# A change to a kernel

A Trainium2 kernel in raw Bass. Each change is traced through the code before it is run; then its result is given, and at the end why.

## The inputs

From the reference program:

~~~python
kernel_name = 'mk_seq_postln_d1_jaxref_r8_15ba76'
_drawn_inputs = setup_inputs
def setup_inputs(seed: int=0):
    np.random.seed(seed)
    _w = jnp.asarray
    def _L0_attn_setup():
        import jax, jax.numpy as jnp
        import numpy as np
        D_MODEL = 256
        N_HEADS = 16
        SEQ_LEN = 256
        BATCH = 2
        BIAS_MAX = 8.0
        def alibi_bias(n_heads, seq_len, dtype):
            pos = jnp.arange(1 - seq_len, 1, dtype=dtype)
            m = jnp.arange(1, n_heads + 1, dtype=dtype) * (BIAS_MAX / n_heads)
            slopes = 1.0 / 2.0 ** m
            return pos[None, :] * slopes[:, None]
        key = jax.random.key(seed)
        k1, k2, k3 = jax.random.split(key, 3)
        s = 1.0 / np.sqrt(D_MODEL)
        x = jax.random.normal(k1, (BATCH, SEQ_LEN, D_MODEL), dtype=jnp.float32)
        Wqkv = jax.random.normal(k2, (3 * D_MODEL, D_MODEL), dtype=jnp.float32) * s
        b_qkv = jnp.zeros((3 * D_MODEL,), dtype=jnp.float32)
        Wout = jax.random.normal(k3, (D_MODEL, D_MODEL), dtype=jnp.float32) * s
        b_out = jnp.zeros((D_MODEL,), dtype=jnp.float32)
        return {'x': x, 'Wqkv': Wqkv, 'b_qkv': b_qkv, 'Wout': Wout, 'b_out': b_out}
    _L0_attn_in = _L0_attn_setup()
    def _L0_ffn_setup():
        import jax, jax.numpy as jnp
        import numpy as np
        TOP_K = 8
        key = jax.random.key(seed)
        k0, k1, k2, k3, k4 = jax.random.split(key, 5)
        B, S, H = (1, 128, 256)
        E, I = (64, 96)
        return {'hidden_states': jax.random.normal(k0, (B, S, H), dtype=jnp.float32), 'gate_w': jax.random.normal(k1, (E, H), dtype=jnp.float32) * 0.02, 'w1': jax.random.normal(k2, (E, H, I), dtype=jnp.float32) * 0.02, 'w3': jax.random.normal(k3, (E, H, I), dtype=jnp.float32) * 0.02, 'w2': jax.random.normal(k4, (E, I, H), dtype=jnp.float32) * 0.02}
    _L0_ffn_in = _L0_ffn_setup()
    _d = {'L0_attn_x': _L0_attn_in['x'], 'L0_attn_Wqkv': _L0_attn_in['Wqkv'], 'L0_attn_b_qkv': _L0_attn_in['b_qkv'], 'L0_attn_Wout': _L0_attn_in['Wout'], 'L0_attn_b_out': _L0_attn_in['b_out'], 'L0_ffn_gate_w': _L0_ffn_in['gate_w'], 'L0_ffn_w1': _L0_ffn_in['w1'], 'L0_ffn_w3': _L0_ffn_in['w3'], 'L0_ffn_w2': _L0_ffn_in['w2']}
    _x0 = _d['L0_attn_x']
    _d['L0_attn_x'] = jax.random.normal(jax.random.fold_in(jax.random.key(seed), 1), (2, 512, 256), dtype=_x0.dtype)
    del _x0
    return _d
def setup_inputs(seed=0):
    import zlib
    import numpy as np
    out = dict(_drawn_inputs(seed))
    spreads = {'L0_attn_b_qkv': (0.0, 0.1), 'L0_attn_b_out': (0.0, 0.1)}
    factors = {'L0_ffn_gate_w': 8.0, 'L0_ffn_w1': 8.0, 'L0_ffn_w3': 8.0, 'L0_ffn_w2': 8.0}
    for name, (base, spread) in spreads.items():
        noise = np.random.default_rng([zlib.crc32(name.encode()), seed]).standard_normal(out[name].shape)
        drawn = base * np.exp(spread * noise) if base else spread * noise
        out[name] = jnp.asarray(drawn.astype(out[name].dtype))
    for name, factor in factors.items():
        out[name] = (out[name] * factor).astype(out[name].dtype)
    return out
~~~

## The kernel

This version passes the check below. Parts that the changes do not touch are left out, as marked.

~~~python
from contextlib import ExitStack
import numpy as np
import concourse.bass as bass
from concourse import mybir
F32 = mybir.dt.float32
BF16 = mybir.dt.bfloat16
F16 = mybir.dt.float16
I32 = mybir.dt.int32
U32 = mybir.dt.uint32
ALU = mybir.AluOpType
ACT = mybir.ActivationFunctionType
AX = mybir.AxisListType
P = 128
NEG = -1.0e30
SLOTS = 3
GR = 4
PRING = 4
NQ = 4
def alibi_rows(heads, seq):
    pos = np.arange(1 - seq, 1, dtype=np.float32)
    m = np.arange(1, heads + 1, dtype=np.float32) * np.float32(8.0 / heads)
    slopes = (np.float32(1.0) / np.float32(2.0) ** m).astype(np.float32)
    bias = slopes[:, None] * pos[None, :]
    rows = np.full((6, heads, seq), 0x3F80, dtype=np.uint16)
    for j in range(3):
        top = bias.view(np.uint32) >> 16
        rows[j] = top
        bias = bias - (top << 16).view(np.float32)
    return rows
def layer(nc, x, w_qkv, b_qkv, w_out, b_out, gate_w, w1, w3, w2, out):
    B, S, D = x.shape
    H, HD = 16, D // 16
    E, _, I = w1.shape
    TOPK = 8
    T = B * S // P
    TB = S // P
    KC = D // P
    G = 4
    UNITS = B * H // G
    NT = E + (B * S * TOPK - E) // P + 1
    ROUNDS = NT + GR
    SURE = B * S * TOPK // P
    EPS = 1e-5
    x_tiles = x.rearrange("b (t p) d -> p (b t) d", p=P)
    out_tiles = out.rearrange("b (t p) d -> (b t) p d", p=P)
    with ExitStack() as ctx:
        def sem(name):
            return ctx.enter_context(nc.semaphore(name))
        def dram(name, shape, dt):
            return nc.dram_tensor(name, shape, dt, kind="Internal").ap()
# ... lines 51 to 55 left out
        def sb(name, shape, dt, c=ctx):
            return c.enter_context(nc.sbuf_tensor(name, shape, dt))
        w13 = sb("w13", [P, E, 2, KC, I], F32)
        X = sb("X", [P, T, D], F32)
# ... lines 60 to 62 left out
        mv = sb("mv", [P, T, 2], F32)
        rstd = sb("rstd", [P, T], F32)
        gateT = sb("gateT", [P, KC, E], F32)
        x1T = sb("x1T", [P, 4, KC, P], F32)
        L = sb("L", [P, T, E], F32)
        Sl = sb("Sl", [P, T, E], F32)
        top8 = sb("top8", [P, T, 8], F32)
        upper = sb("upper", [P, P], BF16)
        onesb = sb("onesb", [P, P], BF16)
        onesf = sb("onesf", [P, E], F32)
        tok_i = sb("tok_i", [P, T], I32)
        tok = sb("tok", [P, T], F32)
        te_row = sb("te_row", [1, ROUNDS], I32)
        used_i = sb("used_i", [1, 1], I32)
        zero = sb("zero", [P, 1, D], F32)
        ids = sb("ids", [P, ROUNDS], U32)
        att = ExitStack()
        Qs = sb("Qs", [102, 4, G, S], BF16, att)
        Ks = sb("Ks", [102, 4, G, S], BF16, att)
        VH = HD + 1
        V = sb("V", [P, T, H * VH + 16], F32, att)
        WoT = sb("WoT", [P, 4, D], F32, att)
        maskA = sb("maskA", [P, P], BF16, att)
        maskB = sb("maskB", [P, P], BF16, att)
        bo = sb("bo", [P, D], F32, att)
        mx = sb("mx", [P, 2, TB, G], F32, att)
        mr = sb("mr", [P, 2, TB, G], F32, att)
        mx3 = sb("mx3", [P, 2, TB, 3, G], BF16, att)
        pro = ExitStack()
        w_raw = sb("w_raw", [P, 6, D], F32, pro)
        WT = sb("WT", [P, KC, 3 * D], F32, pro)
        xT = sb("xT", [P, KC, B * S], F32, pro)
        qk_f = sb("qk_f", [P, 2, S], F32, pro)
        qk_r = sb("qk_r", [P, 2, S], F32, pro)
        qk_p = sb("qk_p", [P, NQ, 3, S], BF16, pro)
        bqk = sb("bqk", [P, 4], F32, pro)
        wo_pad = sb("wo_pad", [P, KC, H * 32], F32, pro)
        bv = Sl[:, 0:D // E, :].rearrange("p a b -> p (a b)")
        wo_raw = L[:, :, :].rearrange("p a b -> p (a b)").rearrange("p (c d) -> p c d", c=KC)
        gate_raw = x1T[0:E, 0, :, :].rearrange("p a b -> p (a b)")
        pro.close()
        PT = sb("PT", [P, PRING, 2, S], F32, att)
        ctxT = sb("ctxT", [P, B, 4, S], F32, att)
        OT = sb("OT", [P, 2, S], F32, att)
        OB = sb("OB", [P, S], F32, att)
        factor = sb("factor", [P, 2, S], F32, att)
        rsum = sb("rsum", [P, S // 32], F32, att)
        mT = sb("mT", [3 * G, 2, S], BF16, att)
        att.close()
        w2s = sb("w2s", [I, E, D], F32)
        Wc = sb("Wc", [P, T, E], F32)
        Mk = sb("Mk", [P, T, E], BF16)
        sl8 = sb("sl8", [P, T, 8], F32)
        slot_u = sb("slot_u", [P, T, 8], U32)
        slot_i = sb("slot_i", [P, T, 8], I32)
        part_i = sb("part_i", [P, 2, T, 8], I32)
        part_h = sb("part_h", [P, 2, T, 8], F16)
        cnt = sb("cnt", [P, 4, E], F32)
# ... lines 121 to 132 left out
        NG = 4
# ... lines 134 to 139 left out
        ps = ctx.enter_context(nc.psum_tensor("ps", [P, 8, 512], F32))
        x_in = [sem(f"x_in{b}") for b in range(B)]
        wqkv_in = sem("wqkv_in"); bias_in = sem("bias_in"); wo_in = sem("wo_in"); rows_in = sem("rows_in")
        consts = sem("consts"); pads = sem("pads")
# ... lines 144 to 149 left out
        mT_ready = sem("mT_ready"); mrow_in = [sem(f"mrow_in{i}") for i in range(4)]
        b_done = sem("b_done"); exp_done = sem("exp_done"); pv_done = sem("pv_done"); ot_ready = sem("ot_ready")
        factor_ready = sem("factor_ready"); ctx_ready = sem("ctx_ready"); proj_ps = sem("proj_ps"); y_ready = sem("y_ready")
        ln_sd = sem("ln_sd"); ln_var = sem("ln_var"); x1_ready = sem("x1_ready"); x1_out = sem("x1_out")
        w13_in = sem("w13_in"); w2_in = sem("w2_in")
        r_xT_ps = sem("r_xT_ps"); r_xT = sem("r_xT"); r_log_ps = sem("r_log_ps"); r_log = sem("r_log")
        mask_ready = sem("mask_ready"); pos_ps = sem("pos_ps"); shifted = sem("shifted"); exps = sem("exps")
        xb_ready = sem("xb_ready"); ohBt_ready = sem("ohBt_ready"); ohA_ready = sem("ohA_ready"); ohB_ready = sem("ohB_ready"); oh_used = sem("oh_used"); te_ready = sem("te_ready"); te_ps = sem("te_ps")
        te_out = sem("te_out"); used_ready = sem("used_ready"); zero_out = sem("zero_out"); tiles_out = sem("tiles_out"); tiles_done = sem("tiles_done"); ids_ready = sem("ids_ready")
        gx_in = [sem(f"gx_in{i}") for i in range(NG)]
        t_ps = sem("t_ps"); gxT_ready = sem("gxT_ready"); gu_ps = sem("gu_ps"); silu_ready = sem("silu_ready")
        a_ready = sem("a_ready"); aT_ps = sem("aT_ps"); aT_ready = sem("aT_ready"); y_ps = sem("y_ps")
        yo_ready = sem("yo_ready"); y_out = [sem(f"y_out{i}") for i in range(4)]
        row_in = [sem(f"row_in{i}") for i in range(8)]
        wk_ready = sem("wk_ready"); rows_used = sem("rows_used"); fin_ready = sem("fin_ready"); out_done = sem("out_done")
        dve_step = sem("dve_step"); pool_step = sem("pool_step")
        jobs = [("wT", 0), ("wT", 1), ("wT", 2)]
        for b in range(B):
# ... lines 168 to 171 left out
        def evacuated(eng, i):
            mine = jobs[i][0] in on_act
            n = sum((j[0] in on_act) == mine for j in jobs[:i + 1])
            eng.wait_ge(act_job if mine else dve_job, n)
        uses = [("A", n) for n in range(16)]
        for u in range(UNITS):
            for n in range(8):
                if u + 2 < UNITS:
                    uses.append(("A", (u + 2) * 8 + n))
                uses.append(("B", u * 8 + n))
        both = len(uses) - 16
        slot_of = {use: n % SLOTS if n < both else n % 2 for n, use in enumerate(uses)}
        def slot_read(eng, use):
            kind, i = use
            eng.wait_ge(max_done if kind == "A" else exp_done, i + 1)
        def slot_free(eng, use):
            before = [v for v in uses[:uses.index(use)] if slot_of[v] == slot_of[use]]
            if before:
                slot_read(eng, before[-1])
        def slot(use):
            return ps[:, 2 * slot_of[use]:2 * slot_of[use] + 2, :]
        def pair_end(t):
            return t - t % 2 + 2
        def router_bank(t):
            return ps[:, 7, t % 2 * 256:t % 2 * 256 + 256] if t < TB else ps[:, 2 + t % TB, 0:256]
        def proj_bank(t):
            bank = 7 if t < TB else 4 + (t - TB) // 2
            return ps[:, bank, t % 2 * D:t % 2 * D + D]
        def expert_rounds(eng, group):
            eng.wait_ge(used_ready, 1)
            used = eng.value_load(used_i[0:1, 0:1], min_val=SURE, max_val=NT - 1)
            with ExitStack() as nest:
                for g in range(ROUNDS // GR):
                    if g > SURE // GR:
                        nest.enter_context(eng.If(used > GR * (g - 1)))
                    group(g)
# ... lines 208 to 210 left out
        def _(sp):
            sp.dma_start(w_raw[:, :, :], w_qkv.rearrange("(r p) d -> p r d", p=P)).then_inc(wqkv_in, 16)
            for b in range(B):
                sp.dma_start(X[:, b * TB:(b + 1) * TB, :], x_tiles[:, b * TB:(b + 1) * TB, :]).then_inc(x_in[b], 16)
            sp.dma_start(bqk[:, :], b_qkv[0:2 * D].rearrange("(c p) -> p c", p=P),
                         allow_slow_non_contiguous=True).then_inc(bias_in, 16)
            sp.dma_start(bv, b_qkv[2 * D:3 * D].partition_broadcast(P)).then_inc(bias_in, 16)
            sp.dma_start(bo[:, :], b_out.partition_broadcast(P)).then_inc(bias_in, 16)
            sp.dma_start(wo_raw, w_out.rearrange("(c p) d -> p c d", p=P)).then_inc(wo_in, 16)
            sp.dma_start(gate_raw, gate_w).then_inc(wo_in, 16)
            sp.dma_start(Ks[96:102, :, :, :], k_rows.rearrange("r (s g) t -> r s g t", s=4)).then_inc(rows_in, 16)
            sp.dma_start(Qs[96:99, :, :, :], k_rows[3:6].rearrange("r (s g) t -> r s g t", s=4)).then_inc(rows_in, 16)
            def write_pieces(r):
                _, b, m = qk_jobs[r]
                for piece, ready in enumerate((part1, part2)):
                    sp.wait_ge(ready, r + 1)
                    sp.dma_start(parts_d[b, m, piece].rearrange("d h t -> h d t"), qk_p[:, r % NQ, piece, :]
                                 ).then_inc(pieces_out[r % NQ], 16)
            def read_stack(u):
                b, g = divmod(u, 4)
                for r in (4 * b + 2 * (g // 2), 4 * b + 2 * (g // 2) + 1):
                    sp.wait_ge(pieces_out[r % NQ], 32 * (r // NQ + 1))
                    sp.wait_ge(third_out[r % NQ], 16 * (r // NQ + 1))
                if u >= 4:
                    sp.wait_ge(b_done, (u - 3) * 8)
                h0 = G * (g % 2)
                both = 1 if u >= 4 else 2
                for dst, m in ((Qs, g // 2), (Ks, 2 + g // 2)):
                    parts = parts_d[b, m, :, :, h0:h0 + both * G, :].rearrange("j d h t -> j d (h t)")
                    for first, n in ((0, 3), (3, 2), (5, 1)):
                        src = parts[0:n] if m >= 2 else parts[3 - n:4 - n].broadcast_to((n, HD, both * G * S))
                        sp.dma_start(dst[first * HD:(first + n) * HD, g:g + both, :, :].rearrange("p g h t -> p (g h t)"), src).then_inc(stack_in[g], 16)
            def load_w13(n):
                e = slice(4 * n, 4 * n + 4)
                for j, w in enumerate((w1, w3)):
                    sp.dma_start(w13[:, e, j, :, :].rearrange("p e c i -> p e (c i)"),
                                 w[e].rearrange("e (p c) i -> p e (c i)", c=KC)).then_inc(w13_in, 16)
            for r in range(len(qk_jobs)):
                write_pieces(r)
                if r in (1, 3):
                    read_stack(r - 1)
            def write_maxima(u):
                sp.wait_ge(mT_ready, u + 1)
                for j in range(3):
                    sp.dma_start(Qs[99 + j:100 + j, u % 4, :, :], mT[G * j:G * j + G, u % 2, :]).then_inc(mrow_in[u % 4], 16)
            write_maxima(0)
            n = 0
            for u in range(UNITS - 1):
                write_maxima(u + 1)
                for k in range(8):
                    if n < E // 4 and k % 2 == 0:
                        sp.wait_ge(b_done, u * 8 + k + 1)
                        load_w13(n)
                        n += 1
                if u < UNITS - 4:
                    read_stack(u + 4)
            sp.wait_ge(consts, 3)
            for t in range(SURE, NT, 8):
                sp.dma_start(y_d[t * P:(t + 8) * P, :].rearrange("(t p) d -> p t d", p=P),
                             zero[:, :, :].broadcast_to((P, 8, D))).then_inc(zero_out, 16)
            sp.wait_ge(x1_ready, T)
            sp.dma_start(x1_d.rearrange("(t p) d -> p t d", p=P), X[:, :, :]).then_inc(x1_out, 16)
            for n in range(8):
                sp.dma_start(w2s[:, 8 * n:8 * n + 8, :], w2[8 * n:8 * n + 8].rearrange("e i d -> i e d")).then_inc(w2_in, 16)
            sp.wait_ge(zero_out, 16 * (NT - SURE) // 8)
            def group(g):
                for t in range(GR * g - 4, GR * g):
                    if g:
                        sp.wait_ge(yo_ready, t + 1)
                        sp.dma_start(y_d[t * P:(t + 1) * P, :], yo[:, t % 4, :]).then_inc(y_out[t % 4], 16)
                for q in y_out:
                    if g:
                        sp.wait_ge(q, 16 * g)
# ... lines 284 to 290 left out
        def _(pool):
            n = 0
            def step(ins):
                nonlocal n
                n += 1
                ins.then_inc(pool_step, 1)
                pool.wait_ge(pool_step, n)
            step(pool.memset(ident[:, :], 1.0))
            step(pool.affine_select(out=ident[:, :], in_=ident[:, :], compare_op=ALU.is_equal, fill=0.0, base=0,
                                    pattern=[[-1, P]], channel_multiplier=1))
            step(pool.memset(wo_pad[:, :, :], 0.0))
            step(pool.memset(zero[:, :, :], 0.0))
            pool.tensor_copy(identb[:, :], ident[:, :]).then_inc(consts, 1)
            step(pool.memset(maskA[:, :], 0.0))
            step(pool.memset(maskB[:, :], 0.0))
            pool.affine_select(out=maskA[:, :], in_=maskA[:, :], compare_op=ALU.is_ge, fill=NEG, base=0,
                               pattern=[[-1, P]], channel_multiplier=1).then_inc(consts, 1)
            pool.affine_select(out=maskB[:, :], in_=maskB[:, :], compare_op=ALU.is_ge, fill=NEG, base=0,
                               pattern=[[1, P]], channel_multiplier=-1).then_inc(consts, 1)
            pool.memset(V[:, :, :], 1.0).then_inc(consts, 1)
            pool.wait_ge(wo_in, 32)
            pool.tensor_copy(wo_pad[:, :, :].rearrange("p c (h d) -> p c h d", d=32)[:, :, :, 0:HD],
                             wo_raw.rearrange("p c (h d) -> p c h d", d=HD)).then_inc(pads, 1)
            for r in range(len(qk_jobs)):
                pool.wait_ge(part2, r + 1)
                pool.tensor_tensor(qk_p[:, r % NQ, 2, :], qk_r[:, r % 2, :], qk_p[:, r % NQ, 1, :],
                                   ALU.subtract).then_inc(part3, 1)
                _, b, m = qk_jobs[r]
                pool.wait_ge(part3, r + 1)
                pool.dma_start(parts_d[b, m, 2].rearrange("d h t -> h d t"), qk_p[:, r % NQ, 2, :]
                               ).then_inc(third_out[r % NQ], 16)
            pool.wait_ge(bias_in, 48)
            pool.wait_ge(pe_job, jobs.index(("xT", B - 1, KC - 1)) + 1)
            for t in range(T):
                pool.tensor_tensor(X[:, t, :], X[:, t, :], bo[:, :], ALU.add).then_inc(xb_ready, 1)
            step(pool.memset(upper[:, :], 1.0))
            pool.affine_select(out=upper[:, :], in_=upper[:, :], compare_op=ALU.is_gt, fill=0.0, base=0,
                               pattern=[[1, P]], channel_multiplier=-1).then_inc(consts, 1)
            pool.memset(onesb[:, :], 1.0).then_inc(consts, 1)
            pool.memset(onesf[:, :], 1.0).then_inc(consts, 1)
            pool.iota(tok_i[:, :], pattern=[[P, T]], base=0, channel_multiplier=1).then_inc(pool_step, 1)
            pool.memset(te_row[:, NT:ROUNDS].bitcast(F32), 0.0).then_inc(consts, 1)
            pool.memset(ids[:, NT:ROUNDS].bitcast(F32), 0.0).then_inc(consts, 1)
            n += 1
            pool.wait_ge(pool_step, n)
            pool.tensor_copy(tok[:, :], tok_i[:, :]).then_inc(consts, 1)
            def normalise(u):
                b, g = divmod(u, 4)
                pool.wait_ge(factor_ready, u + 1)
                pool.tensor_tensor(ctxT[:, b, g, :], OT[:, u % 2, :], factor[:, u % 2, :], ALU.mult).then_inc(ctx_ready, 1)
# ... lines 341 to 343 left out
            step(pool.iota(iota_i[:, :], pattern=[[1, P], [0, 8]], base=0, channel_multiplier=0))
            pool.tensor_copy(iota_h[:, :, :].rearrange("p r k -> p (r k)"), iota_i[:, :]).then_inc(consts, 1)
            pool.wait_ge(x1_out, 16)
            pool.wait_ge(ids_ready, 1)
            def group(g):
                for i in range(GR * g, GR * g + GR):
                    if i >= NG:
                        pool.wait_ge(t_ps, i + 1 - NG)
                    pool.indirect_dma_start(gx[:, i % NG, :], None, x1_d,
                                            bass.IndirectOffsetOnAxis(ids[:, i:i + 1], 0)).then_inc(gx_in[i % NG], 16)
            expert_rounds(pool, group)
            pool.wait_ge(tiles_out, 1)
            pool.wait_ge(tiles_done, 1)
            for n in range(T * TOPK):
                t, k = divmod(n, TOPK)
# ... lines 359 to 363 left out
        def _(act):
            def job(i):
                kind = jobs[i][0]
                bank = ps[:, i % 8, :]
                act.wait_ge(pe_job, i + 1)
                if kind == "wT":
                    g = jobs[i][1]
                    act.copy(WT[:, :, :].rearrange("p c n -> p (c n)")[:, 512 * g:512 * g + 512], bank).then_inc(act_job, 1)
                elif kind == "woT":
                    g = jobs[i][1]
                    act.copy(WoT[:, :, :].rearrange("p g n -> p (g n)")[:, 512 * g:512 * g + 512], bank).then_inc(act_job, 1)
                else:
                    act.copy(gateT[:, :, :].rearrange("p c e -> p (c e)"), bank[:, 0:KC * E]).then_inc(act_job, 1)
            r = 0
            for i, j in enumerate(jobs):
# ... lines 379 to 389 left out
            def max_rows(u):
                act.wait_ge(mT_ps, u + 1)
                if u >= 2:
                    act.wait_ge(mrow_in[(u - 2) % 4], 48 * ((u - 2) // 4 + 1))
                act.copy(mT[:, u % 2, :], ps[0:3 * G, 7, :]).then_inc(mT_ready, 1)
            def probs(u, kb, hp):
                n = u * 8 + 2 * kb + hp
                act.wait_ge(b_done, n + 1)
                if n >= PRING:
                    act.wait_ge(pv_done, n - PRING + 1)
                N = S - kb * P
                act.activation(PT[:, n % PRING, :, 0:N], slot(("B", n))[:, :, 0:N], ACT.Exp).then_inc(exp_done, 1)
            def heads_out(u):
                act.wait_ge(pv_done, 8 * (u + 1))
                if u >= 2:
                    act.wait_ge(ctx_ready, u - 1)
                act.copy(OT[:, u % 2, :], ps[:, 6, :]).then_inc(ot_ready, 1)
            def deviation(b):
                act.wait_ge(ln_var, b + 1)
                act.activation(rstd[:, b * TB:(b + 1) * TB], rstd[:, b * TB:(b + 1) * TB], ACT.Sqrt).then_inc(ln_sd, 1)
            def token_columns(t):
                act.wait_ge(r_xT_ps, pair_end(t) if t < TB else t + 1)
                if t >= 4:
                    act.wait_ge(r_log_ps, t - 3)
                act.copy(x1T[:, t % 4, :, :].rearrange("p c n -> p (c n)"), router_bank(t)[:, 0:KC * P]).then_inc(r_xT, 1)
            act.wait_ge(pe_job, len(jobs))
            act.wait_ge(part3, len(qk_jobs))
# ... lines 417 to 444 left out
            act.wait_ge(te_ps, 1)
            act.copy(te_row[:, 0:NT], ps[0:1, 6, 0:NT]).then_inc(te_out, 1)
            for t in range(T):
                act.wait_ge(ohB_ready, t + 1)
# ... lines 449 to 453 left out
            act.wait_ge(oh_used, T)
            act.copy(ids[:, 0:NT], ps[:, 7, 0:NT]).then_inc(ids_ready, 1)
            def round_(i):
                if i >= 1:
                    t = i - 1
                    act.wait_ge(gu_ps, t + 1)
                    act.activation(silu[:, t % 2, :], ps[:, 2 + t % 2, 0:I], ACT.Silu).then_inc(silu_ready, 1)
                if i >= 4:
                    t = i - 4
                    act.wait_ge(y_ps, t + 1)
                    if t >= 4:
                        act.wait_ge(y_out[t % 4], 16 * (t // 4))
                    act.copy(yo[:, t % 4, :], ps[:, 6 + t % 2, 0:D]).then_inc(yo_ready, 1)
            def group(g):
                for i in range(GR * g, GR * g + GR):
                    round_(i)
# ... lines 470 to 474 left out
        def _(dve):
            n_step = 0
            def step(ins):
                nonlocal n_step
                n_step += 1
                ins.then_inc(dve_step, 1)
                dve.wait_ge(dve_step, n_step)
            def rest(r):
                dve.wait_ge(part1, r + 1)
                if r >= 2:
                    dve.wait_ge(part3, r - 1)
                dve.tensor_tensor(qk_r[:, r % 2, :], qk_f[:, r % 2, :], qk_p[:, r % NQ, 0, :],
                                  ALU.subtract).then_inc(rest1, 1)
            dve.wait_ge(bias_in, 48)
            r = 0
            for i, j in enumerate(jobs):
# ... lines 491 to 496 left out
                elif j[0] == "qk":
# ... lines 498 to 500 left out
                    dve.tensor_scalar(qk_f[:, r % 2, :], bank, bqk[:, m:m + 1], 0.25 if m < 2 else 1.0,
                                      ALU.add, ALU.mult).then_inc(dve_job, 1)
                    if r >= 1:
                        rest(r - 1)
# ... lines 505 to 507 left out
                elif j[0] == "v":
                    for t in (2 * j[1], 2 * j[1] + 1):
                        if t == 0:
                            dve.wait_ge(consts, 4)
                        ins = dve.tensor_tensor(V[:, t, 0:H * VH].rearrange("p (h d) -> p h d", d=VH)[:, :, 0:HD],
                                                bank[:, (t % 2) * D:(t % 2) * D + D].rearrange("p (h d) -> p h d", d=HD),
                                                bv.rearrange("p (h d) -> p h d", d=HD), ALU.add)
                    ins.then_inc(dve_job, 1)
            def row_max(u, i, hp):
                n = u * 8 + 2 * i + hp
                dve.wait_ge(a_done, n + 1)
                if i == 0 and hp == 0 and u >= 2:
                    dve.wait_ge(mT_ps, u - 1)
                dve.tensor_reduce(mx[:, u % 2, i, 2 * hp:2 * hp + 2], slot(("A", n))[:, :, 0:(i + 1) * P],
                                  AX.X, ALU.max).then_inc(max_done, 1)
            def max_parts(u):
                m, rr, m3 = mx[:, u % 2], mr[:, u % 2], mx3[:, u % 2]
                dve.wait_ge(max_done, 8 * (u + 1))
                step(dve.tensor_scalar(m3[:, :, 0, :], m, -1.0, None, ALU.mult))
                step(dve.scalar_tensor_tensor(out=rr, in0=m, scalar=-1.0, in1=m3[:, :, 0, :], op0=ALU.mult, op1=ALU.subtract))
                step(dve.tensor_copy(m3[:, :, 1, :], rr))
                dve.tensor_tensor(m3[:, :, 2, :], rr, m3[:, :, 1, :], ALU.subtract).then_inc(mx3_ready, 1)
            def invert(u):
                dve.wait_ge(ot_ready, u + 1)
                step(dve.transpose(OB[:, :], OT[:, u % 2, :]))
                step(dve.reciprocal(rsum[:, :], OB[:, :].rearrange("p (n r) -> p n r", r=32)[:, :, HD]))
                if u >= 2:
                    dve.wait_ge(ctx_ready, u - 1)
                dve.transpose(factor[:, u % 2, :].rearrange("p (n r) -> p n r", r=32),
                              rsum[:, :].unsqueeze(2).broadcast_to((P, S // 32, 32))).then_inc(factor_ready, 1)
            def residual(t):
                dve.wait_ge(proj_ps, pair_end(t))
                dve.wait_ge(xb_ready, t + 1)
                dve.tensor_tensor(X[:, t, :], proj_bank(t), X[:, t, :], ALU.add).then_inc(y_ready, 1)
                dve.wait_ge(y_ready, t + 1)
                step(dve.bn_stats(stats[:, t, :], X[:, t, :]))
            def variance(b):
                for t in range(b * TB, (b + 1) * TB):
                    ins = dve.bn_aggr(mv[:, t, :], stats[:, t, :])
                step(ins)
                dve.tensor_scalar(rstd[:, b * TB:(b + 1) * TB], mv[:, b * TB:(b + 1) * TB, 1], EPS, None, ALU.add).then_inc(ln_var, 1)
            def first_norm(b):
                dve.wait_ge(ln_sd, b + 1)
                step(dve.reciprocal(rstd[:, b * TB:(b + 1) * TB], rstd[:, b * TB:(b + 1) * TB]))
                for t in range(b * TB, (b + 1) * TB):
                    dve.tensor_scalar(X[:, t, :], X[:, t, :], mv[:, t, 0:1], rstd[:, t:t + 1],
                                      ALU.subtract, ALU.mult).then_inc(x1_ready, 1)
            def route(t):
                dve.wait_ge(r_log_ps, pair_end(t) if t < TB else t + 1)
                step(dve.tensor_copy(L[:, t, :], router_bank(t)[:, 0:E]))
                step(dve.max(top8[:, t, :], L[:, t, :]))
                dve.match_replace(out=Sl[:, t, :], in_to_replace=top8[:, t, :], in_values=L[:, t, :],
                                  imm_value=-3.0e38).then_inc(r_log, 1)
            for u in range(2):
                for i in range(TB):
                    row_max(u, i, 0)
                    row_max(u, i, 1)
                max_parts(u)
            for u in range(UNITS):
                for i in range(TB):
                    if u + 2 < UNITS:
                        row_max(u + 2, i, 0)
                    if u == UNITS - 2 and i == 1:
                        residual(0)
                        residual(1)
                    if i == 2 and u >= 1:
                        invert(u - 1)
                    if u + 2 < UNITS:
                        row_max(u + 2, i, 1)
                    if u == UNITS - 2 and i == 3:
                        residual(2)
                        residual(3)
                if u + 2 < UNITS:
# ... lines 581 to 584 left out
            for t in range(TB):
                route(t)
            invert(UNITS - 1)
            for t in range(TB, T):
                residual(t)
            variance(1)
            first_norm(1)
            for t in range(TB, T):
                route(t)
            dve.wait_ge(r_log, T)
            dve.tensor_tensor(Mk[:, :, :], Sl[:, :, :], L[:, :, :], ALU.not_equal).then_inc(mask_ready, 1)
            dve.tensor_tensor(Wc[:, :, :], L[:, :, :], top8[:, :, 0:1].broadcast_to((P, T, E)), ALU.subtract).then_inc(shifted, 1)
            dve.wait_ge(pos_ps, 2)
            step(dve.tensor_scalar(cnt_i[:, 0, :], ps[:, 1, 0:E], float(P - 1), None, ALU.add))
            step(dve.tensor_scalar(cnt_i[:, 1, :], cnt_i[:, 0, :], 7, None, ALU.logical_shift_right))
            step(dve.tensor_copy(cnt[:, 0, :], cnt_i[:, 1, :]))
            dve.wait_ge(consts, 11)
            step(dve.tensor_tensor_scan(cnt[:, 1, :], onesf[:, :], cnt[:, 0, :], 0.0, ALU.mult, ALU.add))
            dve.tensor_copy(used_i[:, :], cnt[0:1, 1, E - 1:E]).then_inc(used_ready, 1)
            step(dve.tensor_tensor(cnt[:, 2, :], cnt[:, 1, :], cnt[:, 0, :], ALU.subtract))
            step(dve.tensor_scalar(cnt[:, 3, :], cnt[:, 2, :], float(P), 1.0, ALU.mult, ALU.add))
            step(dve.tensor_scalar(te[:, 0:E], cnt[:, 1, :], tok[:, 0:1], None, ALU.is_le))
            step(dve.tensor_reduce(te[:, E:E + 1], te[:, 0:E], AX.X, ALU.add))
            dve.tensor_scalar(te[:, 0:1], te[:, E:E + 1], float(E - 1), None, ALU.min).then_inc(te_ready, 1)
            step(dve.tensor_tensor(Sl[:, :, :], ps[:, 0, :].rearrange("p (t e) -> p t e", e=E),
                                   cnt[:, 3:4, :].broadcast_to((P, T, E)), ALU.add))
# ... lines 611 to 638 left out
            def round_(i):
                dve.wait_ge(t_ps, i + 1)
                dve.tensor_copy(gxT[:, i % 2, :, :].rearrange("p c n -> p (c n)"), ps[:, i % 2, 0:KC * P]).then_inc(gxT_ready, 1)
                if i >= 3:
                    t = i - 3
                    dve.wait_ge(aT_ps, t + 1)
                    if t >= 2:
                        dve.wait_ge(y_ps, t - 1)
                    dve.tensor_copy(aT[:, t % 2, :], ps[0:I, 4 + t % 2, 0:P]).then_inc(aT_ready, 1)
                if i >= 1:
                    t = i - 1
# ... lines 650 to 659 left out
            def group(g):
                for i in range(GR * g, GR * g + GR):
                    round_(i)
            expert_rounds(dve, group)
            dve.wait_ge(wk_ready, T * TOPK)
            for t in range(T):
                for k in range(TOPK):
# ... lines 667 to 670 left out
                    dve.scalar_tensor_tensor(out=X[:, t, :], in0=rows[:, n % 8, :], scalar=wk[:, t, k:k + 1], in1=X[:, t, :],
                                             op0=ALU.mult, op1=ALU.add).then_inc(rows_used, 1)
                dve.wait_ge(rows_used, (t + 1) * TOPK)
                step(dve.bn_stats(stats[:, t, :], X[:, t, :]))
                step(dve.bn_aggr(mv[:, t, :], stats[:, t, :]))
                dve.tensor_scalar(rstd[:, t:t + 1], mv[:, t, 1:2], EPS, None, ALU.add).then_inc(ln_var, 1)
                dve.wait_ge(ln_sd, t + 3)
                step(dve.reciprocal(rstd[:, t:t + 1], rstd[:, t:t + 1]))
# ... lines 679 to 681 left out
        def _(pe):
            pe.wait_ge(consts, 1)
            pe.wait_ge(wqkv_in, 16)
            for i, j in enumerate(jobs):
# ... lines 686 to 719 left out
            for i in range(len(jobs) - 8, len(jobs)):
                evacuated(pe, i)
            pe.wait_ge(consts, 4)
            pe.wait_ge(rows_in, 32)
            def scores_A(u, i, hp):
                s = u % 4
                if i == 0 and hp == 0:
                    if u < 4:
                        pe.wait_ge(stack_in[s - s % 2], 96)
                    else:
                        pe.wait_ge(stack_in[s], 96 * (2 - s % 2))
                n = u * 8 + 2 * i + hp
                slot_free(pe, ("A", n))
                dst = slot(("A", n))
                for j in range(2):
                    h = 2 * hp + j
                    pe.matmul(dst[:, j, 0:(i + 1) * P], Qs[0:99, s, h, i * P:(i + 1) * P], Ks[0:99, s, h, 0:(i + 1) * P],
                              start=True, stop=False)
                    last = pe.matmul(dst[:, j, i * P:(i + 1) * P], identb[:, :], maskA[:, :], start=False, stop=True)
                last.then_inc(a_done, 1)
            def scores_B(u, kb, hp):
                s = u % 4
                if kb == 0 and hp == 0:
                    pe.wait_ge(mrow_in[s], 48 * (u // 4 + 1))
                n = u * 8 + 2 * kb + hp
                slot_free(pe, ("B", n))
                dst = slot(("B", n))
                for j in range(2):
                    h = 2 * hp + j
                    pe.matmul(dst[:, j, 0:S - kb * P], Ks[:, s, h, kb * P:(kb + 1) * P], Qs[:, s, h, kb * P:S],
                              start=True, stop=False)
                    last = pe.matmul(dst[:, j, 0:P], identb[:, :], maskB[:, :], start=False, stop=True)
                last.then_inc(b_done, 1)
# ... lines 753 to 765 left out
            def max_rows(u):
                pe.wait_ge(mx3_ready, u + 1)
                if u:
                    pe.wait_ge(mT_ready, u)
                for i in range(TB):
                    last = pe.matmul(ps[0:3 * G, 7, i * P:(i + 1) * P],
                                     mx3[:, u % 2, i, :, :].rearrange("p j h -> p (j h)"), identb[:, :], start=True, stop=True)
                last.then_inc(mT_ps, 1)
            def project(t):
                if t % 2 == 0:
                    pe.wait_ge(ctx_ready, 4)
                    pe.wait_ge(mT_ready, UNITS)
                    if t:
                        pe.wait_ge(y_ready, t)
                for g in range(4):
                    last = pe.matmul(proj_bank(t), ctxT[:, 0, g, t * P:(t + 1) * P], WoT[:, g, :],
                                     start=(g == 0), stop=(g == 3))
                last.then_inc(proj_ps, 1)
            def project_unit(g):
                pe.wait_ge(ctx_ready, TB + g + 1)
                if g == 0:
                    slot_read(pe, [v for v in uses if slot_of[v] == 2][-1])
                for t in range(TB, T):
                    last = pe.matmul(proj_bank(t), ctxT[:, 1, g, (t - TB) * P:(t - TB + 1) * P], WoT[:, g, :],
                                     start=(g == 0 and t % 2 == 0), stop=(g == 3 and t % 2 == 1))
                    if g == 3:
                        last.then_inc(proj_ps, 1)
            def turn(t):
                pe.wait_ge(x1_ready, t + 1)
                if t >= 2:
                    pe.wait_ge(r_log, min(t - t % 2, TB))
                for c in range(KC):
                    last = pe.transpose(router_bank(t)[:, c * P:(c + 1) * P], X[:, t, c * P:(c + 1) * P], ident[:, :])
                last.then_inc(r_xT_ps, 1)
            def logits(t):
                pe.wait_ge(r_xT, pair_end(t) if t < TB else t + 1)
                for c in range(KC):
                    last = pe.matmul(router_bank(t)[:, 0:E], x1T[:, t % 4, c, :], gateT[:, c, :], start=(c == 0), stop=(c == KC - 1))
                last.then_inc(r_log_ps, 1)
            for i in range(TB):
                for hp in range(2):
                    scores_A(0, i, hp)
            for i in range(TB):
                if i == 1:
                    max_rows(0)
                for hp in range(2):
                    scores_A(1, i, hp)
            for u in range(UNITS):
                for i in range(TB):
                    for hp in range(2):
                        if u + 2 < UNITS:
                            scores_A(u + 2, i, hp)
                        scores_B(u, i, hp)
                    if i == 0 and u + 1 < UNITS:
                        max_rows(u + 1)
                    if i:
                        values(u, i - 1)
                    elif u:
                        values(u - 1, TB - 1)
                    if u == UNITS - 2 and i % 2 == 1:
                        project(i - 1)
                        project(i)
# ... lines 828 to 841 left out
            logits(2)
            logits(3)
            project_unit(2)
            project_unit(3)
            for t in range(TB, T):
                turn(t)
            for t in range(TB, T):
                logits(t)
            pe.wait_ge(consts, 11)
            pe.wait_ge(mask_ready, 1)
            for t in range(T):
                for q in range(t + 1):
                    last = pe.matmul(ps[:, 0, t * E:(t + 1) * E], upper[:, :] if q == t else onesb[:, :], Mk[:, q, :],
                                     start=(q == 0), stop=(q == t))
            last.then_inc(pos_ps, 1)
            for q in range(T):
                last = pe.matmul(ps[:, 1, 0:E], onesb[:, :], Mk[:, q, :], start=(q == 0), stop=(q == T - 1))
            last.then_inc(pos_ps, 1)
            pe.wait_ge(te_ready, 1)
            pe.matmul(ps[0:1, 6, 0:NT], te[:, 0:1], ident[:, :], start=True, stop=True).then_inc(te_ps, 1)
            for t in range(T):
                pe.wait_ge(ohA_ready, t + 1)
                pe.wait_ge(ohBt_ready, t + 1)
                for k in range(TOPK):
                    last = pe.matmul(ps[:, 7, 0:NT], ohA[:, t % 2, :, k], ohBt[:, t % 2, :, k], start=(t == 0 and k == 0),
                                     stop=(t == T - 1 and k == TOPK - 1))
                last.then_inc(oh_used, 1)
            pe.wait_ge(te_out, 1)
            pe.wait_ge(w13_in, 16 * 2 * E // 4)
            e = {}
            def round_(i):
# ... lines 873 to 878 left out
                if i >= 3:
                    t = i - 3
                    pe.wait_ge(a_ready, t + 1)
                    pe.transpose(ps[0:I, 4 + t % 2, 0:P], act_a[:, t % 2, :], ident[:, :]).then_inc(aT_ps, 1)
                if i >= 1:
                    t = i - 1
# ... lines 885 to 899 left out
            def group(g):
                for i in range(GR * g, GR * g + GR):
                    round_(i)
            expert_rounds(pe, group)
            pe.drain().then_inc(tiles_done, 1)
_INS = ['L0_attn_x', 'L0_attn_Wqkv', 'L0_attn_b_qkv', 'L0_attn_Wout', 'L0_attn_b_out', 'L0_ffn_gate_w', 'L0_ffn_w1',
        'L0_ffn_w3', 'L0_ffn_w2']
_OUTS = [((2, 512, 256), 'float32')]
def kernel(**inputs):
# ... lines 909 to 914 left out
    for name in _INS:
        a = _np.ascontiguousarray(inputs[name])
        arrays[f"in_{name}_dram"] = a
        args.append(nc.dram_tensor(f"in_{name}_dram", a.shape, _mybir.dt.from_np(a.dtype), kind="ExternalInput").ap())
    for i, (shape, dtype) in enumerate(_OUTS):
        dt = _mybir.dt.from_np(_np.dtype(dtype))
        args.append(nc.dram_tensor(f"out_{i}_dram", shape, dt, kind="ExternalOutput").ap())
# ... lines 922 to 926 left out
~~~

## The check

Each version is built for the chip and then run in the instruction-level simulator with its race detector on. The run must end, and the outputs must be finite and agree with the reference within bounds. A version can fail by a data race, a semaphore race, a deadlock, NaN or inf, wrong values, a read of memory that it has not written, or a refusal by the build. The simulator fills memory that was never written with NaN and refuses most reads of bytes that still belong to an earlier tile.

## Change 1, to the kernel above

~~~diff
--- before.py
+++ after.py
@@ -66,6 +66,7 @@
         x1T = sb("x1T", [P, 4, KC, P], F32)
         L = sb("L", [P, T, E], F32)
         Sl = sb("Sl", [P, T, E], F32)
+        Mk = sb("Mk", [P, T, E], BF16)
         top8 = sb("top8", [P, T, 8], F32)
         upper = sb("upper", [P, P], BF16)
         onesb = sb("onesb", [P, P], BF16)
@@ -74,7 +75,6 @@
         tok = sb("tok", [P, T], F32)
         te_row = sb("te_row", [1, ROUNDS], I32)
         used_i = sb("used_i", [1, 1], I32)
-        zero = sb("zero", [P, 1, D], F32)
         ids = sb("ids", [P, ROUNDS], U32)
         att = ExitStack()
         Qs = sb("Qs", [102, 4, G, S], BF16, att)
@@ -84,7 +84,8 @@
         WoT = sb("WoT", [P, 4, D], F32, att)
         maskA = sb("maskA", [P, P], BF16, att)
         maskB = sb("maskB", [P, P], BF16, att)
-        bo = sb("bo", [P, D], F32, att)
+        bo = sb("bo", [P, 1, D], F32, att)
+        zero = bo
         mx = sb("mx", [P, 2, TB, G], F32, att)
         mr = sb("mr", [P, 2, TB, G], F32, att)
         mx3 = sb("mx3", [P, 2, TB, 3, G], BF16, att)
@@ -96,7 +97,8 @@
         qk_r = sb("qk_r", [P, 2, S], F32, pro)
         qk_p = sb("qk_p", [P, NQ, 3, S], BF16, pro)
         bqk = sb("bqk", [P, 4], F32, pro)
-        wo_pad = sb("wo_pad", [P, KC, H * 32], F32, pro)
+        wo_pad = w13[:, E - 3:E, :, :, :].rearrange("p e j c i -> p (e j c i)")[:, 0:KC * H * 32].rearrange(
+            "p (c n) -> p c n", c=KC)
         bv = Sl[:, 0:D // E, :].rearrange("p a b -> p (a b)")
         wo_raw = L[:, :, :].rearrange("p a b -> p (a b)").rearrange("p (c d) -> p c d", c=KC)
         gate_raw = x1T[0:E, 0, :, :].rearrange("p a b -> p (a b)")
@@ -111,7 +113,6 @@
         att.close()
         w2s = sb("w2s", [I, E, D], F32)
         Wc = sb("Wc", [P, T, E], F32)
-        Mk = sb("Mk", [P, T, E], BF16)
         sl8 = sb("sl8", [P, T, 8], F32)
         slot_u = sb("slot_u", [P, T, 8], U32)
         slot_i = sb("slot_i", [P, T, 8], I32)
@@ -155,7 +156,7 @@
         r_xT_ps = sem("r_xT_ps"); r_xT = sem("r_xT"); r_log_ps = sem("r_log_ps"); r_log = sem("r_log")
         mask_ready = sem("mask_ready"); pos_ps = sem("pos_ps"); shifted = sem("shifted"); exps = sem("exps")
         xb_ready = sem("xb_ready"); ohBt_ready = sem("ohBt_ready"); ohA_ready = sem("ohA_ready"); ohB_ready = sem("ohB_ready"); oh_used = sem("oh_used"); te_ready = sem("te_ready"); te_ps = sem("te_ps")
-        te_out = sem("te_out"); used_ready = sem("used_ready"); zero_out = sem("zero_out"); tiles_out = sem("tiles_out"); tiles_done = sem("tiles_done"); ids_ready = sem("ids_ready")
+        te_out = sem("te_out"); used_ready = sem("used_ready"); zero_ready = sem("zero_ready"); zero_out = sem("zero_out"); tiles_out = sem("tiles_out"); tiles_done = sem("tiles_done"); ids_ready = sem("ids_ready")
         gx_in = [sem(f"gx_in{i}") for i in range(NG)]
         t_ps = sem("t_ps"); gxT_ready = sem("gxT_ready"); gu_ps = sem("gu_ps"); silu_ready = sem("silu_ready")
         a_ready = sem("a_ready"); aT_ps = sem("aT_ps"); aT_ready = sem("aT_ready"); y_ps = sem("y_ps")
@@ -176,9 +177,9 @@
         uses = [("A", n) for n in range(16)]
         for u in range(UNITS):
             for n in range(8):
+                uses.append(("B", u * 8 + n))
                 if u + 2 < UNITS:
                     uses.append(("A", (u + 2) * 8 + n))
-                uses.append(("B", u * 8 + n))
         both = len(uses) - 16
         slot_of = {use: n % SLOTS if n < both else n % 2 for n, use in enumerate(uses)}
         def slot_read(eng, use):
@@ -215,7 +216,7 @@
             sp.dma_start(bqk[:, :], b_qkv[0:2 * D].rearrange("(c p) -> p c", p=P),
                          allow_slow_non_contiguous=True).then_inc(bias_in, 16)
             sp.dma_start(bv, b_qkv[2 * D:3 * D].partition_broadcast(P)).then_inc(bias_in, 16)
-            sp.dma_start(bo[:, :], b_out.partition_broadcast(P)).then_inc(bias_in, 16)
+            sp.dma_start(bo[:, 0, :], b_out.partition_broadcast(P)).then_inc(bias_in, 16)
             sp.dma_start(wo_raw, w_out.rearrange("(c p) d -> p c d", p=P)).then_inc(wo_in, 16)
             sp.dma_start(gate_raw, gate_w).then_inc(wo_in, 16)
             sp.dma_start(Ks[96:102, :, :, :], k_rows.rearrange("r (s g) t -> r s g t", s=4)).then_inc(rows_in, 16)
@@ -264,15 +265,15 @@
                         n += 1
                 if u < UNITS - 4:
                     read_stack(u + 4)
-            sp.wait_ge(consts, 3)
+            sp.wait_ge(zero_ready, 1)
             for t in range(SURE, NT, 8):
                 sp.dma_start(y_d[t * P:(t + 8) * P, :].rearrange("(t p) d -> p t d", p=P),
                              zero[:, :, :].broadcast_to((P, 8, D))).then_inc(zero_out, 16)
             sp.wait_ge(x1_ready, T)
             sp.dma_start(x1_d.rearrange("(t p) d -> p t d", p=P), X[:, :, :]).then_inc(x1_out, 16)
+            sp.wait_ge(zero_out, 16 * (NT - SURE) // 8)
             for n in range(8):
                 sp.dma_start(w2s[:, 8 * n:8 * n + 8, :], w2[8 * n:8 * n + 8].rearrange("e i d -> i e d")).then_inc(w2_in, 16)
-            sp.wait_ge(zero_out, 16 * (NT - SURE) // 8)
             def group(g):
                 for t in range(GR * g - 4, GR * g):
                     if g:
@@ -298,8 +299,7 @@
             step(pool.memset(ident[:, :], 1.0))
             step(pool.affine_select(out=ident[:, :], in_=ident[:, :], compare_op=ALU.is_equal, fill=0.0, base=0,
                                     pattern=[[-1, P]], channel_multiplier=1))
-            step(pool.memset(wo_pad[:, :, :], 0.0))
-            step(pool.memset(zero[:, :, :], 0.0))
+            step(pool.memset(wo_pad, 0.0))
             pool.tensor_copy(identb[:, :], ident[:, :]).then_inc(consts, 1)
             step(pool.memset(maskA[:, :], 0.0))
             step(pool.memset(maskB[:, :], 0.0))
@@ -309,7 +309,7 @@
                                pattern=[[1, P]], channel_multiplier=-1).then_inc(consts, 1)
             pool.memset(V[:, :, :], 1.0).then_inc(consts, 1)
             pool.wait_ge(wo_in, 32)
-            pool.tensor_copy(wo_pad[:, :, :].rearrange("p c (h d) -> p c h d", d=32)[:, :, :, 0:HD],
+            pool.tensor_copy(wo_pad.rearrange("p c (h d) -> p c h d", d=32)[:, :, :, 0:HD],
                              wo_raw.rearrange("p c (h d) -> p c h d", d=HD)).then_inc(pads, 1)
             for r in range(len(qk_jobs)):
                 pool.wait_ge(part2, r + 1)
@@ -322,7 +322,9 @@
             pool.wait_ge(bias_in, 48)
             pool.wait_ge(pe_job, jobs.index(("xT", B - 1, KC - 1)) + 1)
             for t in range(T):
-                pool.tensor_tensor(X[:, t, :], X[:, t, :], bo[:, :], ALU.add).then_inc(xb_ready, 1)
+                pool.tensor_tensor(X[:, t, :], X[:, t, :], bo[:, 0, :], ALU.add).then_inc(xb_ready, 1)
+            pool.wait_ge(xb_ready, T)
+            pool.memset(zero[:, :, :], 0.0).then_inc(zero_ready, 1)
             step(pool.memset(upper[:, :], 1.0))
             pool.affine_select(out=upper[:, :], in_=upper[:, :], compare_op=ALU.is_gt, fill=0.0, base=0,
                                pattern=[[1, P]], channel_multiplier=-1).then_inc(consts, 1)
@@ -556,8 +558,9 @@
                 dve.wait_ge(r_log_ps, pair_end(t) if t < TB else t + 1)
                 step(dve.tensor_copy(L[:, t, :], router_bank(t)[:, 0:E]))
                 step(dve.max(top8[:, t, :], L[:, t, :]))
-                dve.match_replace(out=Sl[:, t, :], in_to_replace=top8[:, t, :], in_values=L[:, t, :],
-                                  imm_value=-3.0e38).then_inc(r_log, 1)
+                step(dve.match_replace(out=Sl[:, t, :], in_to_replace=top8[:, t, :], in_values=L[:, t, :],
+                                       imm_value=-3.0e38))
+                dve.tensor_tensor(Mk[:, t, :], Sl[:, t, :], L[:, t, :], ALU.not_equal).then_inc(mask_ready, 1)
             for u in range(2):
                 for i in range(TB):
                     row_max(u, i, 0)
@@ -565,13 +568,13 @@
                 max_parts(u)
             for u in range(UNITS):
                 for i in range(TB):
+                    if i == 2 and u >= 1:
+                        invert(u - 1)
                     if u + 2 < UNITS:
                         row_max(u + 2, i, 0)
                     if u == UNITS - 2 and i == 1:
                         residual(0)
                         residual(1)
-                    if i == 2 and u >= 1:
-                        invert(u - 1)
                     if u + 2 < UNITS:
                         row_max(u + 2, i, 1)
                     if u == UNITS - 2 and i == 3:
@@ -591,10 +594,8 @@
             first_norm(1)
             for t in range(TB, T):
                 route(t)
-            dve.wait_ge(r_log, T)
-            dve.tensor_tensor(Mk[:, :, :], Sl[:, :, :], L[:, :, :], ALU.not_equal).then_inc(mask_ready, 1)
             dve.tensor_tensor(Wc[:, :, :], L[:, :, :], top8[:, :, 0:1].broadcast_to((P, T, E)), ALU.subtract).then_inc(shifted, 1)
-            dve.wait_ge(pos_ps, 2)
+            dve.wait_ge(pos_ps, T)
             step(dve.tensor_scalar(cnt_i[:, 0, :], ps[:, 1, 0:E], float(P - 1), None, ALU.add))
             step(dve.tensor_scalar(cnt_i[:, 1, :], cnt_i[:, 0, :], 7, None, ALU.logical_shift_right))
             step(dve.tensor_copy(cnt[:, 0, :], cnt_i[:, 1, :]))
@@ -793,7 +794,7 @@
             def turn(t):
                 pe.wait_ge(x1_ready, t + 1)
                 if t >= 2:
-                    pe.wait_ge(r_log, min(t - t % 2, TB))
+                    pe.wait_ge(mask_ready, min(t - t % 2, TB))
                 for c in range(KC):
                     last = pe.transpose(router_bank(t)[:, c * P:(c + 1) * P], X[:, t, c * P:(c + 1) * P], ident[:, :])
                 last.then_inc(r_xT_ps, 1)
@@ -802,6 +803,15 @@
                 for c in range(KC):
                     last = pe.matmul(router_bank(t)[:, 0:E], x1T[:, t % 4, c, :], gateT[:, c, :], start=(c == 0), stop=(c == KC - 1))
                 last.then_inc(r_log_ps, 1)
+            def places(q):
+                if q == 0:
+                    pe.wait_ge(consts, 11)
+                pe.wait_ge(mask_ready, q + 1)
+                pe.matmul(ps[:, 0, q * E:(q + 1) * E], upper[:, :], Mk[:, q, :], start=(q == 0), stop=(q == T - 1))
+                if q < T - 1:
+                    pe.matmul(ps[:, 0, (q + 1) * E:T * E].rearrange("p (t e) -> p t e", e=E), onesb[:, :],
+                              Mk[:, q:q + 1, :].broadcast_to((P, T - 1 - q, E)), start=False, stop=False)
+                pe.matmul(ps[:, 1, 0:E], onesb[:, :], Mk[:, q, :], start=(q == 0), stop=(q == T - 1)).then_inc(pos_ps, 1)
             for i in range(TB):
                 for hp in range(2):
                     scores_A(0, i, hp)
@@ -813,9 +823,9 @@
             for u in range(UNITS):
                 for i in range(TB):
                     for hp in range(2):
+                        scores_B(u, i, hp)
                         if u + 2 < UNITS:
                             scores_A(u + 2, i, hp)
-                        scores_B(u, i, hp)
                     if i == 0 and u + 1 < UNITS:
                         max_rows(u + 1)
                     if i:
@@ -845,18 +855,12 @@
             project_unit(3)
             for t in range(TB, T):
                 turn(t)
+            for t in range(TB):
+                places(t)
             for t in range(TB, T):
                 logits(t)
-            pe.wait_ge(consts, 11)
-            pe.wait_ge(mask_ready, 1)
-            for t in range(T):
-                for q in range(t + 1):
-                    last = pe.matmul(ps[:, 0, t * E:(t + 1) * E], upper[:, :] if q == t else onesb[:, :], Mk[:, q, :],
-                                     start=(q == 0), stop=(q == t))
-            last.then_inc(pos_ps, 1)
-            for q in range(T):
-                last = pe.matmul(ps[:, 1, 0:E], onesb[:, :], Mk[:, q, :], start=(q == 0), stop=(q == T - 1))
-            last.then_inc(pos_ps, 1)
+            for t in range(TB, T):
+                places(t)
             pe.wait_ge(te_ready, 1)
             pe.matmul(ps[0:1, 6, 0:NT], te[:, 0:1], ident[:, :], start=True, stop=True).then_inc(te_ps, 1)
             for t in range(T):
~~~

### Trace

1. Inventory, in diff order.
- `Mk` moves from after `att.close()` to the persistent region.
- `zero` is dropped as a buffer and becomes an alias of `bo`, now `[P, 1, D]`.
- `wo_pad` becomes a view of `w13` experts 61..63.
- A semaphore `zero_ready` is added.
- `uses` lists B before A.
- SP waits `zero_ready` and moves the `zero_out` wait ahead of the `w2s` loads.
- Pool drops one memset, then waits `xb_ready` T and zeroes `bo`.
- `route` writes `Mk[:, t]` and increments `mask_ready`. `r_log` loses its printed increment.
- `invert(u - 1)` moves before `row_max(u + 2, 2, 0)`.
- `pos_ps` is awaited at T, and `turn` waits `mask_ready`.
- `places(q)` on PE replaces the block over banks 0 and 1.
- PE issues B before A.

2. Layout. `Mk` takes 8·64·2 = 1024 B and `zero` took 256·4 = 1024 B, so the base of `att` does not move. Offsets from that base: Qs 16384, Ks to 32768, V 9216 to 41984, WoT to 46080, masks to 46592, `bo` 46592..47616. `w2s` covers 0..65536, so it is the only later buffer over `bo`. The buffers after `Wc` shift down by 1024. `ctxT` spans 64448..80832, so `sl8` at 67584 lay inside it before too (68608). The positions of the hidden buffers cannot be formed.

3. Does anyone read `bo` after it is zeroed? Its readers are the eight Pool adds, and `pool.wait_ge(xb_ready, T)` stands between them and the memset. The input DMA is covered by `bias_in` 48. SP waits `zero_ready` 1 before the eight zero DMAs ((128-64)/8 = 8, 128 increments). `w2s` overwrites those bytes only after `zero_out` 128. The `consts` count is untouched, because the old zero memset used `step`: identb, maskA, maskB, V, upper, onesb, onesf, te_row, ids, tok and iota_h make 11.

4. `wo_pad` view: one expert holds 2·2·96 = 384 floats, three hold 1152, and 2·16·32 = 1024 are needed. The view is contiguous in the free dimension. `load_w13(15)` writes experts 60..63 at u=3, k=6 after `b_done` 31. The woT jobs precede every score on PE, and the closing `evacuated` waits stand before the scores. The padded columns are read long before the weights land. The PE lines that index `wo_pad` are left out.

5. Slots. The list has 16 + 64 + 48 = 128 uses, `both` = 112, and the new list is A0..A15, B0, A16, B1, A17 and so on. PE issues exactly this, since `scores_B(u, i, hp)` precedes `scores_A(u + 2, i, hp)`.
- First: B0 is index 16, slot 1, after index 13 (A13). A17 at 19 reuses B0's slot and waits `exp_done` 1.
- Middle: B(u,3,0) waits for the maximum of A(u+2,2,0).
- Last shared: A63 is index 111, slot 0. B48 at 112 is slot 0 and waits `max_done` 64. B49 at 113 takes slot 1, last used by A62 at 109.
- Slot 2's last use is index 110, B47, so `project_unit` waits its exp before writing banks 4 and 5.

6. Can the new order lock? At unit u, A(u+2,0,1) waits exp of B(u,0,0) before PE reaches `max_rows(u + 1)`. That exp needs `b_done` 8u+1 and `pv_done` 8u-3, the latter issued in the previous unit. `mrow_in` for unit u comes from `write_maxima(u)`, whose preceding SP wait asks only for B of units up to u-2. `stack_in` for unit v+2 comes from `read_stack`, after B of units up to v-2. If ACT ran its `max_rows(u + 1)` ahead of `probs(u, 0, 0)` there would be a cycle; that ACT order is left out.

7. `invert(u - 1)` earlier: it needs `ot_ready` u, hence `pv_done` 8u, hence `values(u-1, 3)`, issued at i=0. B(u,2,0) needs the maximum of A(u+2,1,0), and B(u,2,1) that of A(u+2,1,1), both before the invert on DVE. Only B(u,3,0) hangs on a maximum behind it. For u=6 and 7 no `row_max` is issued and DVE's order is unchanged. A cycle would require ACT to place `heads_out(u-1)` after `probs(u, 3, 0)`; the place is left out.

8. `route`: `match_replace` is now inside `step`, so `Sl[:, t]` is complete before `not_equal` reads it. `L` and `top8` were stepped, so the later `Wc` subtraction has its operands. `Mk` no longer overlaps attention buffers. The later overwrite of `Sl` follows `pos_ps` 8, which follows `mask_ready` 8. `turn(2)` waits `mask_ready` 2 and `turn(4..7)` wait 4, matching the old `r_log` values. No printed wait on `r_log` remains.

9. `places`, values. For q=0, `start=True` writes bank 0 columns 0:64. The Trainium skill's PSUM page says this clears the bits of the whole bank. The broadcast matmul then writes columns 64:512 with clear bits and overwrites. For q=1, `upper` accumulates on 64:128 and ones on 128:512 (6·64 = 384). For q=6 the remainder is 448:512, and q=7 adds only `upper`. Block t thus holds all q<t through ones plus its own `upper` term, as before. Bank 1 is a separate group started at q=0 and stopped at q=7.

10. Is the broadcast matmul legal? Output `[P, 7-q, 64]` matches the moving shape, the widest is 448 columns within one bank, and both operands are bf16. The middle step of 0 is a free-dimension read. Does it matter that only the last block gets `stop=True`? The same page says `last_mm` has no observable effect, and the printed `project_unit` packs two outputs under one stop.

11. Banks and order around `places`. Banks 0 and 1 last held slot 0 scores. `turn(4)` awaited `x1_ready` 5, which follows projections, `ctx_ready` 8, and therefore all exps. ACT and DVE meanwhile touch banks 2..5. `pos_ps` rises once per q to 8. The TensorE page states that matmuls complete in program order, so 8 also covers bank 0.

12. `consts` 11 is now needed before `logits(4)`. Pool has all normalisations behind it once `project_unit(3)` can run. The gate before `iota_i` is left out (lines 341 to 343); nothing printed makes it depend on logits 4..7.

13. Weighing: slots, aliases and counts close on printed lines. The riskiest new access is the early write of banks 0 and 1 in `places(0)`, closed by the `x1_ready` wait in `turn`. Residual risk lies in the hidden ACT order and the hidden Pool gate. The forecast is a pass.

Verdict before the run: it passes the check (chance of passing: 85 in 100).

### Result

The version passed the check.

## Why change 1 passed

A near version failed with a data race:

~~~text
RaceCondition: Single-core race (core 0)
WRITE(w2s) without proper synchronization with prior op READ(bo) that updates zero_out to 128, but this WRITE only waited on zero_out >= 0. Both are SDMA packets (numbered per (queue, engine) ring, over the whole run, in the order their producers registered them): prior is packets on HWDGE queue of SP (qSPDynamicHW) engines 0,1,2,3,4,5,6,7,8,9,10,11,12,13,14,15 (#125 on engine 0); current is packets on HWDGE queue of SP (qSPDynamicHW) engines 0,1,2,3,4,5,6,7,8,9,10,11,12,13,14,15 (#132 on engine 0): the two DMAs spray these bytes over their engines differently (or the simulator does not know w [cut]
[cut]
~~~

From that version to this one:

~~~diff
--- before.py
+++ after.py
@@ -272,7 +272,7 @@
             sp.wait_ge(x1_ready, T)
             sp.dma_start(x1_d.rearrange("(t p) d -> p t d", p=P), X[:, :, :]).then_inc(x1_out, 16)
+            sp.wait_ge(zero_out, 16 * (NT - SURE) // 8)
             for n in range(8):
                 sp.dma_start(w2s[:, 8 * n:8 * n + 8, :], w2[8 * n:8 * n + 8].rearrange("e i d -> i e d")).then_inc(w2_in, 16)
-            sp.wait_ge(zero_out, 16 * (NT - SURE) // 8)
             def group(g):
                 for t in range(GR * g - 4, GR * g):
~~~

The easiest place to break was the zero source. With `zero = bo`, it lies in attention memory, which `w2s` reuses. From the start of `att`, `bo` covers bytes 46592 to 47616 and `w2s` covers 0 to 65536, so the load of experts 40 to 47 overwrites it.

The eight DMAs that read `zero` each add 16 to `zero_out`. This version places `sp.wait_ge(zero_out, 16 * (NT - SURE) // 8)`, that is 128, before the `w2s` loads. All eight reads have therefore ended before any load is issued.

The near version had the same wait after the loads. Its message names exactly this pair: `WRITE(w2s)` against `READ(bo)`, with the write having waited only on `zero_out >= 0`. The wait on `x1_ready` covers DVE work and says nothing about those reads.

In the kernel before the change, `zero` was a buffer of its own outside `w2s`, so the late wait was harmless.

The deciding rule is that issue order on SP does not order two DMAs that spray the shared bytes over their engines differently, and a wait for the full completion count does. The DMA skill page states that nothing orders DMAs across the 16 engines. The message adds that these two spray the bytes over their engines differently, or that the simulator lacks some knowledge, which the cut hides. Harm on a chip follows from that page but was not run.

Earlier, `pool.wait_ge(xb_ready, T)` keeps the zeroing behind the eight adds that read `bo`.

The trace in hindsight. Step 3 decided the case: it set the `w2s` overwrite after `zero_out` 128, which is the order that the near version lacked. Step 2 supplied the overlap, and its bytes recount correctly. Step 13 ranked `places(0)` as the riskiest access instead.

Step 7 is false in "Only B(u,3,0) hangs on a maximum behind it". `B(u,3,1)` has offset 7 and reuses the slot of `A` offset 5, so it waits for the maximum of `A(u+2,2,1)`, which also follows `invert`.

Steps 4, 6, 7 and 12 leave points to left-out lines: the `wo_pad` readers, the order of work on ACT, and the Pool gate. For the simulator, the pass settles that neither cycle forms and that the broadcast matmul of step 10 is accepted.

To carry over. When a DMA source becomes an alias inside memory that a later DMA overwrites, check that the issuing queue waits for the full completion count of the reads before it issues the overwrite, because order on the queue does not protect those bytes when the two DMAs spray them over their engines differently.
